# A change to a kernel

A Trainium2 kernel in Tile for eight cores. Each change is traced through the code before it is run; then its result is given, and at the end why.

## The inputs

From the reference program:

~~~python
kernel_name = 'mk_xattn_ffn_d1_seqx_r4_626ebd'
~~~

The reference program's inputs, by name, type and shape, before any split over the cores:

~~~text
x: bfloat16 [2, 512, 512]
ctx_512: bfloat16 [2, 1024, 128]
L0_xattn_Wq: bfloat16 [2048, 512]
L0_xattn_w_kc_q: bfloat16 [16, 128, 384]
L0_xattn_w_kc_kv: bfloat16 [16, 128, 128]
L0_xattn_W_qr: bfloat16 [16, 384, 64]
L0_xattn_W_kr: bfloat16 [16, 128, 64]
L0_xattn_Wo: bfloat16 [512, 2048]
L0_ffn_gate_w: bfloat16 [2048, 512]
L0_ffn_gate_b: bfloat16 [2048]
L0_ffn_val_w: bfloat16 [2048, 512]
L0_ffn_val_b: bfloat16 [2048]
L0_ffn_out_w: bfloat16 [512, 2048]
L0_ffn_out_b: bfloat16 [512]
~~~

## The kernel

This version passes the check below. Parts that the changes do not touch are left out, as marked.

~~~python
import ml_dtypes
import numpy as np
import concourse.bass as bass
import concourse.tile as tile
from concourse import mybir
from concourse.libnrt import PhysicalAddress, logical_to_physical_core_id
from concourse.kernels.custom_comms.operand import get_peer_info
BF = mybir.dt.bfloat16
F8 = mybir.dt.float8e4
F32 = mybir.dt.float32
OP = mybir.AluOpType
AF = mybir.ActivationFunctionType
AX = mybir.AxisListType
ET = mybir.EngineType
HS = ("core_b", "hbm")
ALL = ("core_a", "core_b", "hbm")
ZLO = 1e-20
ZHI = 1e30
GE = (ET.PE, ET.DVE, ET.Activation, ET.Pool, ET.SP)
MAGIC = 12582912.0
GROUP = [list(range(8))]
def input_shard_spec():
# ... lines 23 to 35 left out
def _q_tables():
    inv = (1.0 / 10000.0 ** (np.arange(0, 384, 2, dtype=np.float32) / np.float32(384))).astype(np.float32)
    f = np.arange(512, dtype=np.float32)[:, None] * inv[None, :]
    sin = np.repeat(np.sin(f), 2, axis=-1).T
    cos = np.repeat(np.cos(f), 2, axis=-1).T
    sp = np.concatenate([sin[192:], -sin[:192]], axis=0)
    t = np.stack([cos.reshape(3, 128, 512), sp.reshape(3, 128, 512)])
    return np.ascontiguousarray(t.transpose(2, 1, 0, 3)).astype(ml_dtypes.bfloat16)
def _kv_tables():
    inv = (1.0 / 10000.0 ** (np.arange(0, 128, 2, dtype=np.float32) / np.float32(128))).astype(np.float32)
    f = np.arange(1024, dtype=np.float32)[:, None] * inv[None, :]
    sin = np.repeat(np.sin(f), 2, axis=-1)
    cos = np.repeat(np.cos(f), 2, axis=-1)
    sg = np.concatenate([-sin[:, :64], sin[:, 64:]], axis=1)
    t = np.stack([cos, sg]).reshape(2, 128, 8, 128)
    return np.ascontiguousarray(t.transpose(1, 0, 2, 3)).astype(ml_dtypes.bfloat16)
def _route(arm, r):
    lg = arm.logical - arm.logical % 8 + r
    pa = PhysicalAddress.from_phys(logical_to_physical_core_id(lg, arm.node_id_4), node_id=arm.node_id_4)
    return get_peer_info(arm.pa, pa)
def _some_engines(mask, n, start):
    bits = [i for i in range(16) if mask >> i & 1]
    return sum(1 << bits[(start + k) % len(bits)] for k in range(n))
def kernel(tc: tile.TileContext, ins: dict, outs: list) -> None:
    nc = tc.nc
    V, A, T, G, SP = nc.vector, nc.scalar, nc.tensor, nc.gpsimd, nc.sync
    out = outs[0]
    qtab_d = nc.inline_tensor(_q_tables(), name="qtab")
    kvtab_d = nc.inline_tensor(_kv_tables(), name="kvtab")
    ident_d = nc.inline_tensor(np.eye(128).astype(ml_dtypes.bfloat16), name="identc")
    with (
        tc.tile_pool(name="w", bufs=1) as W,
        tc.tile_pool(name="work", bufs=2) as K,
        tc.tile_pool(name="ptp", bufs=4) as PTP,
        tc.tile_pool(name="ps_s", bufs=3, space=bass.MemoryType.PSUM) as PS,
        tc.tile_pool(name="ps_a", bufs=1, space=bass.MemoryType.PSUM) as PA,
        tc.tile_pool(name="ps_c", bufs=3, space=bass.MemoryType.PSUM) as PC,
        tc.manual_schedule(engines={ET.PE, ET.DVE, ET.Activation, ET.SP, ET.Pool}),
    ):
        xt = W.tile([128, 4, 512], BF, name="xt", tag="e6")
        xr = ins["x"][0, :, :].rearrange("(t p) d -> p t d", p=128)
        ident = W.tile([128, 128], BF, name="ident")
        wq = W.tile([128, 4, 512], BF, name="wq", tag="e7")
        wqs = ins["L0_xattn_Wq"][:, :].rearrange("(h p) d -> p h d", p=128)
        wqr = W.tile([128, 4, 3, 64], BF, name="wqr")
        wkr = W.tile([128, 4, 64], BF, name="wkr")
        wkcq = W.tile([128, 4, 384], BF, name="wkcq")
        wkcqs = ins["L0_xattn_w_kc_q"][:, :, :].rearrange("h k q -> k h q")
        ctx = W.tile([128, 8, 128], BF, name="ctx")
        kvtab = W.tile([128, 2, 8, 128], BF, name="kvtab_s", tag="e8")
        qtab = W.tile([128, 3, 2, 512], BF, name="qtab_s", tag="e1")
        SP.dma_start(out=xt[:, 0, :], in_=xr[:, 0, :])
        A.dma_start(out=xt[:, 1, :], in_=xr[:, 1, :])
        SP.dma_start(out=ident[:], in_=ident_d[:])
        A.dma_start(out=wq[:, 0, :], in_=wqs[:, 0, :])
        SP.dma_start(out=xt[:, 2, :], in_=xr[:, 2, :])
        A.dma_start(out=xt[:, 3, :], in_=xr[:, 3, :])
        SP.dma_start(out=wqr[:], in_=ins["L0_xattn_W_qr"][:, :, :].rearrange("h (p c) r -> p h c r", c=3))
        SP.dma_start(out=wkr[:], in_=ins["L0_xattn_W_kr"][:, :, :].rearrange("h d r -> d h r"))
        SP.dma_start(out=ctx[:], in_=ins["ctx_512"][0, :, :].rearrange("(p b) d -> p b d", p=128))
        SP.dma_start(out=wkcq[:, 0, :], in_=wkcqs[:, 0, :])
        SP.dma_start(out=kvtab[:], in_=kvtab_d[:])
        for c in range(3):
            SP.dma_start(out=qtab[:, c, :, :], in_=qtab_d[:, c, :, :])
        SP.dma_start(out=wq[:, 1:4, :], in_=wqs[:, 1:4, :])
        SP.dma_start(out=wkcq[:, 1:4, :], in_=wkcqs[:, 1:4, :])
        wgv = W.tile([128, 2, 2, 512], BF, name="wgv", tag="e2")
        for i, n in enumerate(("L0_ffn_gate_w", "L0_ffn_val_w")):
            SP.dma_start(out=wgv[:, i, :, :], in_=ins[n][:, :].rearrange("(j p) d -> p j d", p=128))
        wout = W.tile([128, 4, 256], BF, name="wout")
        SP.dma_start(out=wout[:], in_=ins["L0_ffn_out_w"][:, :].rearrange("(o p) h -> p o h", p=128))
        wkv = W.tile([128, 4, 128], BF, name="wkv")
        SP.dma_start(out=wkv[:], in_=ins["L0_xattn_w_kc_kv"][:, :, :].rearrange("h k d -> k h d"))
        wo = W.tile([128, 4, 512], BF, name="wo")
        SP.dma_start(out=wo[:], in_=ins["L0_xattn_Wo"][:, :].rearrange("(o p) h -> p o h", p=128))
        pid = SP.partition_id()
        grp = SP.snap(pid % 4)
        xown = W.tile([128, 512], BF, name="xown")
        SP.dma_start(out=xown[:], in_=ins["x"][0, bass.ds(grp * 128, 128), :])
        gbr = W.tile([2, 2048], BF, name="gbr")
        vb = W.tile([128, 2048], BF, name="vb")
        ob = W.tile([128, 512], BF, name="ob")
        SP.dma_start(out=ob[:], in_=ins["L0_ffn_out_b"][:].unsqueeze(0).partition_broadcast(128))
        SP.dma_start(out=gbr[:], in_=ins["L0_ffn_gate_b"][:].unsqueeze(0).partition_broadcast(2))
        SP.dma_start(out=vb[:], in_=ins["L0_ffn_val_b"][:].unsqueeze(0).partition_broadcast(128))
        negh = W.tile([128, 4], F32, name="negh")
        V.memset(negh[:], -0.5)
        onesf = W.tile([128, 128], F32, name="onesf")
        V.memset(onesf[:], 1.0)
        c128 = W.tile([128, 1], F32, name="c128")
        V.memset(c128[:], 128.0)
        wz = W.tile([128, 512], BF, name="wz")
        V.memset(wz[:], 0.0)
        kvr = W.tile([128, 8, 136], BF, name="kvr")
        G.memset(kvr[:, :, 128:129], 1.0)
        dum = W.tile([128, 1], F32, name="dum")
        A.activation(out=dum[:], in_=negh[:, 0:1], func=AF.Exp)
        def psc(dt=F32):
            return PC.tile([128, 512] if dt == F32 else [128, 1024], dt, tag="c", name="psc")
        def warm(n, m=512, pool=None):
            if pool is None:
                wp = PA.tile([128, 512], F32, tag="av", name="wp")
            else:
                wp = PS.tile([128, 512], F32, tag="sc", name="wp")
            for _ in range(n):
                T.matmul(wp[:, 0:m], lhsT=wz[:, 0:128], rhs=wz[:, 0:m], start=True, stop=True)
        def a4(ap, a=4):
            return ap.rearrange("p (a b) -> p a b", a=a)
        def ecopy(eng, dst, srct):
            if eng is A:
                A.copy(out=dst, in_=srct)
            else:
                V.tensor_copy(out=dst, in_=srct)
        wqT = W.tile([128, 4, 512], BF, name="wqT")
        wqrT = W.tile([128, 2, 448], BF, name="wqrT")
        wkrT = W.tile([128, 2, 128], BF, name="wkrT")
        wfold = W.tile([128, 4, 6, 128], BF, name="wfold")
        woT = W.tile([128, 4, 512], BF, name="woT")
        vo = W.tile([128, 4, 512], BF, name="vo")
        starts = [0, 128, 256, 192, 320, 64]
        def wq_tr(h, eng=None):
            pt = psc(BF)
            for d in range(4):
                T.transpose(pt[:, d * 128 : (d + 1) * 128], wq[:, h, d * 128 : (d + 1) * 128], ident[:])
            if eng is V:
                V.tensor_copy(out=wqT[:, :, h * 128 : (h + 1) * 128], in_=a4(pt[:, 0:512]))
            else:
                A.copy(out=wqT[:, :, h * 128 : (h + 1) * 128], in_=a4(pt[:, 0:512]))
        def rope_tr(p):
            pt = psc(BF)
            for c in range(3):
                for j in range(2):
                    T.transpose(
                        pt[64 * j : 64 * j + 64, c * 128 : (c + 1) * 128], wqr[:, 2 * p + j, c, :], ident[:]
                    )
            T.transpose(
                pt[:, 384:512], wkr[:, 2 * p : 2 * p + 2, :].rearrange("p h r -> p (h r)"), ident[:]
            )
            A.copy(
                out=wqrT[:, p, 0:384].rearrange("p (a c) -> p c a", c=3), in_=a4(pt[:, 0:384], 3)
            )
            A.copy(out=wkrT[:, p, :], in_=pt[:, 384:512])
            A.copy(out=wqrT[:, p, 384:448], in_=wqrT[:, p, 0:64])
        def fold(h, eng):
            lo = 64 * (h % 2)
            for part in range(2):
                pf = psc()
                for c in range(3):
                    s0 = starts[part * 3 + c]
                    T.matmul(
                        pf[:, c * 128 : (c + 1) * 128],
                        lhsT=wqrT[lo : lo + 64, h // 2, s0 : s0 + 128],
                        rhs=wkrT[lo : lo + 64, h // 2, :], start=True, stop=True,
                    )
                dst = wfold[:, h, part * 3 : part * 3 + 3, :]
                if eng is A:
                    A.copy(out=dst, in_=a4(pf[:, 0:384], 3))
                else:
                    V.tensor_copy(out=dst, in_=a4(pf[:, 0:384], 3))
        def vo_tr(h, eng):
            pt = psc(BF)
            for o in range(4):
                T.transpose(pt[:, o * 128 : (o + 1) * 128], wo[:, o, h * 128 : (h + 1) * 128], ident[:])
            ecopy(eng, woT[:, h, :], pt[:, 0:512])
        def vo_mm(h, eng):
            pf = psc()
            T.matmul(pf[:], lhsT=wkv[:, h, :], rhs=woT[:, h, :], start=True, stop=True)
            ecopy(eng, vo[:, h, :], pf[:])
        lnT = W.tile([128, 4, 512], BF, name="lnT")
        qpT = W.tile([128, 4, 512], BF, name="qpT")
        st_q = {}
        def qhk(h):
            pq = psc()
            for d in range(4):
                T.matmul(
                    pq[:], lhsT=wqT[:, d, h * 128 : (h + 1) * 128], rhs=lnT[:, d, :], start=d == 0, stop=d == 3
                )
            qT = K.tile([128, 512], BF, name="qT")
            A.copy(out=qT[:], in_=pq[:])
            st_q["qT"] = qT
            st_q["u"] = K.tile([128, 3, 2, 512], BF, name="u")
        def qbig(h, c):
            pb = psc()
            T.matmul(pb[:], lhsT=wkcq[:, h, c * 128 : (c + 1) * 128], rhs=st_q["qT"][:], start=True, stop=True)
            qb = K.tile([128, 512], BF, name="qb")
            A.copy(out=qb[:], in_=pb[:])
            for k in range(2):
                V.tensor_tensor(out=st_q["u"][:, c, k, :], in0=qb[:], in1=qtab[:, c, k, :], op=OP.mult)
        def qrot(h, cs):
            if 0 in cs:
                st_q["pq2"] = psc()
            pq2 = st_q["pq2"]
            for c in cs:
                for k in range(2):
                    T.matmul(
                        pq2[:], lhsT=wfold[:, h, k * 3 + c, :], rhs=st_q["u"][:, c, k, :],
                        start=k + c == 0, stop=k + c == 3,
                    )
            if 2 in cs:
                V.tensor_copy(out=qpT[:, h, :], in_=pq2[:])
        mv = W.tile([128, 4, 2], F32, name="mv")
        rstd = W.tile([128, 4], F32, name="rstd")
        def ln_stats(t):
            st = K.tile([128, 6], F32, name="st")
            V.bn_stats(out=st[:], in_=xt[:, t, :])
            V.bn_aggr(out=mv[:, t, :], in_=st[:])
            ve = K.tile([128, 1], F32, name="ve")
            V.tensor_scalar(out=ve[:], in0=mv[:, t, 1:2], scalar1=1e-5, scalar2=None, op0=OP.add)
            G.tensor_tensor(out=rstd[:, t : t + 1], in0=ve[:], in1=negh[:, 0:1], op=OP.pow)
        def ln_apply(t):
            ln = K.tile([128, 512], BF, name="ln")
            V.tensor_scalar(
                out=ln[:], in0=xt[:, t, :], scalar1=mv[:, t, 0:1], scalar2=rstd[:, t : t + 1],
                op0=OP.subtract, op1=OP.mult,
            )
            pt = psc(BF)
            for d in range(4):
                T.transpose(pt[:, d * 128 : (d + 1) * 128], ln[:, d * 128 : (d + 1) * 128], ident[:])
            A.copy(out=lnT[:, :, t * 128 : (t + 1) * 128], in_=a4(pt[:, 0:512]))
        pq0 = PS.tile([128, 512], F32, tag="sc", name="pq0")
        def qhk0(t):
            for d in range(4):
                T.matmul(
                    pq0[:, t * 128 : (t + 1) * 128], lhsT=wqT[:, d, 0:128], rhs=lnT[:, d, t * 128 : (t + 1) * 128],
                    start=d == 0, stop=d == 3,
                )
        ln_stats(0)
        ln_stats(1)
        warm(7)
        wq_tr(0)
        ln_apply(0)
        ln_stats(2)
        warm(2)
        ln_apply(1)
        rope_tr(0)
        ln_stats(3)
        qhk0(0)
        warm(1)
        ln_apply(2)
        qhk0(1)
        warm(1)
        ln_apply(3)
        qhk0(2)
        warm(1)
        qhk0(3)
        st_q["qT"] = K.tile([128, 512], BF, name="qT")
        st_q["u"] = K.tile([128, 3, 2, 512], BF, name="u")
        A.copy(out=st_q["qT"][:], in_=pq0[:])
        warm(1)
        fall = [W.tile([128, 8, 256], BF, name="fall%d" % f) for f in range(2)]
        for f in range(2):
            G.memset(fall[f][:], 0.0)
        kt = W.tile([128, 8, 128], BF, name="kt")
        kc = W.tile([128, 8, 128], BF, name="kc")
        V.tensor_tensor(out=kt[:, :, 0:64], in0=ctx[:, :, 64:128], in1=kvtab[:, 1, :, 0:64], op=OP.mult)
        V.tensor_tensor(out=kt[:, :, 64:128], in0=ctx[:, :, 0:64], in1=kvtab[:, 1, :, 64:128], op=OP.mult)
        V.tensor_tensor(out=kc[:], in0=ctx[:], in1=kvtab[:, 0, :, :], op=OP.mult)
        V.tensor_tensor(out=kvr[:, :, 0:128], in0=kc[:], in1=kt[:], op=OP.add)
        kvrT = W.tile([128, 1024], BF, name="kvrT")
        qbig(0, 0)
        qbig(0, 1)
        qbig(0, 2)
        fold(0, A)
        pk = psc(BF)
        for b in range(8):
            T.transpose(pk[:, b * 128 : (b + 1) * 128], kvr[:, b, 0:128], ident[:])
        A.copy(out=kvrT[:, 0:512], in_=pk[:, 0:512])
        A.copy(out=kvrT[:, 512:1024], in_=pk[:, 512:1024])
        qrot(0, (0, 1, 2))
        rope_tr(1)
        wsrc = (wgv[:, 0, :, :], wgv[:, 1, :, :], wout[:, :, :])
        asum = W.tile([128, 3], F32, name="asum")
        hp = W.tile([128, 3], F32, name="hp")
        hn = W.tile([128, 3], F32, name="hn")
        gsc = W.tile([128, 3], F32, name="gsc")
        wgvT = W.tile([128, 2, 4, 256], BF, name="wgvT")
        woutT = W.tile([128, 2, 512], BF, name="woutT")
        wgvA = [W.tile([128, 8, 4, 256], BF, name="wgvA%d" % i) for i in range(2)]
        woutA = W.tile([128, 8, 2, 512], BF, name="woutA")
        def gam_sum(i, eng):
            if eng is A:
                junk = K.tile([128, 1024], BF, name="junk", tag="ka")
                A.activation(
                    out=junk[:], in_=wsrc[i].rearrange("p a b -> p (a b)"), func=AF.Abs,
                    accum_out=asum[:, i : i + 1],
                )
                return
            V.tensor_reduce(
                out=asum[:, i : i + 1], in_=wsrc[i].rearrange("p a b -> p (a b)"), axis=AX.X, op=OP.add,
                apply_absolute_value=True,
            )
        gall = W.tile([16, 8, 3], F32, name="gall")
        def gam_send():
            pg = psc()
            T.matmul(pg[0:16, 0:3], lhsT=onesf[:, 0:16], rhs=asum[:], start=True, stop=True)
            gs = W.tile([16, 3], F32, name="gs")
            V.tensor_copy(out=gs[:], in_=pg[0:16, 0:3])
            with tc.collective(replica_groups=GROUP, shared_outs=[gall[:]], sems=1) as cc:
                inc = cc.remote_dma_broadcast_einops(
                    gall[:], gs[:], remote_sem=cc.sems[0], repeat="R p f -> S p R f"
                )
                cc.wait_inc(cc.sems[0], inc, acquire=[gall[:]])
        def gam_get():
# ... lines 339 to 342 left out
            gam = W.tile([128, 3], F32, name="gam")
# ... lines 344 to 351 left out
        def tern_q(i):
            sf = wsrc[i].rearrange("p a b -> p (a b)")
            lo = K.tile([128, 1024], BF, name="tlo", tag="ka")
            hi = K.tile([128, 1024], BF, name="thi", tag="kc")
            qw = K.tile([128, 1024], BF, name="qw", tag="kb")
            V.tensor_scalar(out=lo[:], in0=sf, scalar1=hn[:, i : i + 1], scalar2=None, op0=OP.is_lt)
            V.tensor_scalar(out=hi[:], in0=sf, scalar1=hp[:, i : i + 1], scalar2=None, op0=OP.is_gt)
            V.tensor_tensor(out=qw[:], in0=hi[:], in1=lo[:], op=OP.subtract)
            st_w[i] = qw
        def tern_t(i):
            qw = st_w[i]
            pt = psc(BF)
# ... lines 364 to 379 left out
        def gather(dst, srct):
            with tc.collective(replica_groups=GROUP, shared_outs=[dst], sems=1) as cc:
                inc = cc.remote_dma_broadcast_einops(dst, srct, remote_sem=cc.sems[0], repeat="R p f -> S p R f")
                cc.wait_inc(cc.sems[0], inc, acquire=[dst])
        def gather_w(i):
            gather(
                wgvA[i][:].rearrange("p r b c -> p r (b c)"), wgvT[:, i, :, :].rearrange("p b c -> p (b c)")
            )
        def gather_o():
            gather(woutA[:].rearrange("p r a b -> p r (a b)"), woutT[:].rearrange("p a b -> p (a b)"))
        ctxT = W.tile([128, 4, 512], BF, name="ctxT")
        part = W.tile([128, 4, 512], BF, name="part")
        zall = W.tile([128, 4, 4], F32, name="zall")
        st_a = {}
        def S(h, lb):
            sc = PS.tile([128, 512], F32, tag="sc", name="sc")
            T.matmul(sc[:], lhsT=kvrT[:, lb * 128 : (lb + 1) * 128], rhs=qpT[:, h, :], start=True, stop=True)
            pe = PTP.tile([128, 512], BF, name="pe")
            A.activation(out=pe[:], in_=sc[:], func=AF.Exp)
            st_a[lb] = pe
        def AV(h, lb):
            if lb == 0:
                st_a["av"] = PA.tile([128, 4, 256], F32, tag="av", name="av")
            av = st_a["av"]
            for sb in range(4):
                T.matmul(
                    av[:, sb, 0:129], lhsT=st_a[lb][:, sb * 128 : (sb + 1) * 128], rhs=kvr[:, lb, 0:129],
                    start=lb == 0 and sb % 2 == 0, stop=lb == 7 and sb % 2 == 1,
                )
        def norm(h):
            av = st_a["av"]
            rz = K.tile([128, 4], F32, name="rz")
            V.reciprocal(out=rz[:], in_=av[:, :, 128])
            cn = K.tile([128, 4, 128], BF, name="cn")
            for f in range(2) if h == 3 else [slice(0, 4)]:
                fs = slice(2 * f, 2 * f + 2) if h == 3 else f
                n = 2 if h == 3 else 4
                V.tensor_tensor(
                    out=cn[:, fs, :], in0=av[:, fs, 0:128],
                    in1=rz[:, fs].unsqueeze(2).broadcast_to([128, n, 128]), op=OP.mult,
                )
            V.tensor_copy(out=zall[:, h, :], in_=av[:, :, 128])
            st_a["cn"] = cn
        def cn_tr(h):
            pt = psc(BF)
            for sb in range(4):
                T.transpose(pt[:, sb * 128 : (sb + 1) * 128], st_a["cn"][:, sb, :], ident[:])
            V.tensor_copy(out=ctxT[:, h, :], in_=pt[:, 0:512])
        def run(fs):
            for f in fs:
                f[0](*f[1:])
        fills = {
            0: {2: [(wq_tr, 1, V), (gam_sum, 0, V), (gam_sum, 1, V)], 4: [(fold, 1, V), (gam_sum, 2, A)],
                9: [(wq_tr, 2), (gam_send,)]},
            1: {2: [(fold, 2, V)], 4: [(gam_get,), (tern_q, 0)], 8: [(tern_t, 0), (gather_w, 0)], 9: [(wq_tr, 3)]},
            2: {2: [(fold, 3, V), (tern_q, 1)], 8: [(tern_t, 1), (gather_w, 1)], 9: [(vo_tr, 0, A)]},
            3: {2: [(vo_mm, 0, V), (vo_tr, 1, A)], 3: [(vo_mm, 1, V), (vo_tr, 2, A), (tern_q, 2)],
                4: [(vo_mm, 2, V), (vo_tr, 3, A)], 5: [(vo_mm, 3, V)], 6: [(tern_t, 2)]},
        }
        pos = []
        def proj(h):
            if not pos:
                pos.extend(PC.tile([128, 512], F32, tag="c", name="po") for _ in range(3))
                pos.append(PS.tile([128, 512], F32, tag="sc", name="po"))
            for sb in range(4):
                T.matmul(
                    pos[sb][:], lhsT=ctxT[:, h, sb * 128 : (sb + 1) * 128], rhs=vo[:, h, :],
                    start=h == 0, stop=h == 3,
                )
        for h in range(4):
            def fill(k):
                run(fills[h].get(k, []))
# ... lines 452 to 497 left out
        zc1 = W.tile([128, 16], F32, name="zc1")
        zc2 = W.tile([128, 16], F32, name="zc2")
        zcn = W.tile([128, 1], F32, name="zcn")
        zflat = zall[:].rearrange("p a b -> p (a b)")
        V.tensor_scalar(out=zc1[:], in0=zflat, scalar1=ZLO, scalar2=None, op0=OP.is_ge)
        V.scalar_tensor_tensor(
            out=zc2[:], in0=zflat, scalar=ZHI, in1=zc1[:], op0=OP.is_le, op1=OP.mult, accum_out=zcn[:]
        )
        warm(3, pool=PS)
        pt = PS.tile([128, 1024], BF, tag="sc", name="pt3")
        for sb in range(4):
            T.transpose(pt[:, sb * 128 : (sb + 1) * 128], st_a["cn"][:, sb, :], ident[:])
        A.copy(out=ctxT[:, 3, 0:256], in_=pt[:, 0:256])
        V.tensor_copy(out=ctxT[:, 3, 256:512], in_=pt[:, 256:512])
        pz = PA.tile([128, 512], F32, tag="av", name="pz")
        T.matmul(pz[0:1, 0:1], lhsT=zcn[:], rhs=onesf[:, 0:1], start=True, stop=True)
        zi = W.tile([1, 1], mybir.dt.int32, name="zi")
        V.tensor_copy(out=zi[:], in_=pz[0:1, 0:1])
        proj(3)
        for sb in range(4):
            ecopy(A if sb % 2 == 0 else V, part[:, sb, :], pos[sb][:])
        good = nc.values_load(zi[0:1, 0:1], engines=GE, min_val=0, max_val=2048)
        with tc.If(good < 2048):
            qf = qpT[:].rearrange("p h s -> p (h s)")
            cf = ctxT[:].rearrange("p h s -> p (h s)")
            with tc.For_i(0, 16, 1) as it:
                off = it * 128
                m2 = K.tile([128, 2], F32, name="m2")
                nm = K.tile([128, 1], F32, name="nm")
                scs = []
                for f in range(2):
                    sc = PS.tile([128, 512], F32, tag="sc", name="scf")
                    T.matmul(
                        sc[:], lhsT=qf[:, bass.ds(off, 128)], rhs=kvrT[:, 512 * f : 512 * f + 512],
                        start=True, stop=True,
                    )
                    V.tensor_reduce(out=m2[:, f : f + 1], in_=sc[:], axis=AX.X, op=OP.max)
# ... lines 535 to 537 left out
                pf = K.tile([128, 1024], BF, name="pf", tag="ka")
# ... lines 539 to 543 left out
                pfT = K.tile([128, 1024], BF, name="pfT", tag="kb")
# ... lines 545 to 551 left out
                rzf = K.tile([128, 1], F32, name="rzf")
                V.reciprocal(out=rzf[:], in_=avf[:, 128:129])
                cnf = K.tile([128, 128], BF, name="cnf")
# ... lines 555 to 566 left out
        recv = W.tile([128, 4, 512], BF, name="recv", tag="e6")
        with tc.collective(replica_groups=GROUP, shared_outs=[recv[:]], sems=1, stream="p") as cc:
            for arm in tc.SwitchCoreId([ET.Pool], n=128):
# ... lines 570 to 572 left out
                for j in range(4):
                    pi = _route(arm, base + j)
                    trs.append(
                        bass.RemoteDMATransfer(
                            dma_engine_mask=_some_engines(pi.peer_dma_mask, 4, 4 * j),
                            srcs=[part[:, j, :]],
                            dsts=[bass.Dst(recv[:, r % 4, :], rid=pi.peer_routing_id, pnc=pi.peer_pid,
                                           write_sem=cc.sems[0].sem)],
# ... lines 581 to 584 left out
        gather_o()
        A.activation(out=dum[:], in_=negh[:, 0:1], func=AF.Silu)
        xs = psc()
        T.matmul(xs[:], lhsT=ident[:], rhs=xown[:], start=True, stop=False)
        warm(14)
        for j in range(4):
            T.matmul(xs[:], lhsT=ident[:], rhs=recv[:, j, :], start=False, stop=j == 3)
        st2 = W.tile([128, 6], F32, name="st2")
        mv2 = W.tile([128, 2], F32, name="mv2")
        V.bn_stats(out=st2[:], in_=xs[:])
        V.bn_aggr(out=mv2[:], in_=st2[:])
        ve2 = W.tile([128, 1], F32, name="ve2")
        rs2 = W.tile([128, 1], F32, name="rs2")
        rl2 = W.tile([128, 1], F32, name="rl2")
        r127 = W.tile([128, 1], F32, name="r127")
        V.tensor_scalar(out=ve2[:], in0=mv2[:, 1:2], scalar1=1e-5, scalar2=None, op0=OP.add)
        G.tensor_tensor(out=rs2[:], in0=ve2[:], in1=negh[:, 0:1], op=OP.pow)
        G.tensor_scalar(out=rl2[:], in0=rs2[:], scalar1=127.0 * 1e5, scalar2=None, op0=OP.mult)
        xc = W.tile([128, 512], F32, name="xc", tag="e5")
        V.tensor_scalar(out=xc[:], in0=xs[:], scalar1=mv2[:, 0:1], scalar2=None, op0=OP.subtract)
        mx = W.tile([128, 1], F32, name="mx")
        V.tensor_reduce(out=mx[:], in_=xc[:], axis=AX.X, op=OP.max, apply_absolute_value=True)
        imx = W.tile([128, 1], F32, name="imx")
        V.reciprocal(out=imx[:], in_=mx[:])
        sx = W.tile([128, 1], F32, name="sx")
        V.tensor_scalar(out=sx[:], in0=imx[:], scalar1=127.0, scalar2=rl2[:], op0=OP.mult, op1=OP.min)
        warm(17)
        xq = W.tile([128, 512], BF, name="xq")
        xq1 = W.tile([128, 512], F32, name="xq1", tag="e4")
        xqT = W.tile([128, 4, 128], BF, name="xqT")
        xb = W.tile([128, 512], F32, name="xb", tag="e8")
        sls = [slice(0, 256), slice(256, 512)]
        for sl in sls:
            V.tensor_scalar(out=xq1[:, sl], in0=xc[:, sl], scalar1=sx[:], scalar2=127.0, op0=OP.mult, op1=OP.min)
        for sl in sls:
            V.tensor_scalar(out=xq1[:, sl], in0=xq1[:, sl], scalar1=-128.0, scalar2=MAGIC, op0=OP.max, op1=OP.add)
        for sl in sls:
            V.tensor_scalar(out=xq[:, sl], in0=xq1[:, sl], scalar1=MAGIC, scalar2=None, op0=OP.subtract)
        gx = W.tile([128, 1], F32, name="gx")
        V.tensor_scalar(out=gx[:], in0=mx[:], scalar1=rs2[:], scalar2=1e-5, op0=OP.mult, op1=OP.max)
        sgv = W.tile([128, 2], F32, name="sgv")
        V.tensor_scalar(out=sgv[:], in0=gsc[:, 0:2], scalar1=gx[:], scalar2=None, op0=OP.mult)
        for f in range(2):
            pt = psc(BF)
            for d in range(2):
                T.transpose(
                    pt[:, d * 128 : (d + 1) * 128], xq[:, f * 256 + d * 128 : f * 256 + (d + 1) * 128], ident[:]
                )
            A.copy(out=xqT[:, 2 * f : 2 * f + 2, :].rearrange("p a b -> p (a b)"), in_=pt[:, 0:256])
        warm(2)
        isg = W.tile([128, 1], F32, name="isg")
        V.reciprocal(out=isg[:], in_=sgv[:, 0:1])
        hl = W.tile([128, 2], BF, name="hl")
        V.tensor_copy(out=hl[:, 0:1], in_=isg[:])
        V.tensor_tensor(out=hl[:, 1:2], in0=isg[:], in1=hl[:, 0:1], op=OP.subtract)
        hlT = W.tile([2, 128], BF, name="hlT")
        hh = W.tile([128, 4, 512], F32, name="hh", tag="e1")
        hm = W.tile([128, 5], F32, name="hm")
        for c in range(4):
            ga = PS.tile([128, 512], F32, tag="sc", name="ga")
            va = psc()
            for d in range(4):
                T.matmul(va[:], lhsT=xqT[:, d, :], rhs=wgvA[1][:, 2 * c : 2 * c + 2, d, :], start=d == 0, stop=d == 3)
            if c == 0:
                ph = psc(BF)
                T.transpose(ph[0:2, 0:128], hl[:], ident[:])
                V.tensor_copy(out=hlT[:], in_=ph[0:2, 0:128])
            for d in range(4):
                T.matmul(ga[:], lhsT=xqT[:, d, :], rhs=wgvA[0][:, 2 * c : 2 * c + 2, d, :], start=d == 0, stop=False)
            T.matmul(ga[:], lhsT=hlT[:], rhs=gbr[:, c * 512 : (c + 1) * 512], start=False, stop=True)
            g2 = K.tile([128, 512], F32, name="g2", tag="kb")
            v1 = K.tile([128, 512], F32, name="v1", tag="kc")
            V.scalar_tensor_tensor(
                out=v1[:], in0=va[:], scalar=sgv[:, 1:2], in1=vb[:, c * 512 : (c + 1) * 512],
                op0=OP.mult, op1=OP.add,
            )
            if c == 0:
                V.tensor_tensor(out=xb[:], in0=xs[:], in1=ob[:], op=OP.add)
            for sl, k in ([(slice(0, 512), c)] if c < 3 else [(sls[0], 3), (sls[1], 4)]):
                A.activation(out=g2[:, sl], in_=ga[:, sl], func=AF.Silu, scale=sgv[:, 0:1])
                V.tensor_tensor(out=hh[:, c, sl], in0=g2[:, sl], in1=v1[:, sl], op=OP.mult)
                V.tensor_reduce(
                    out=hm[:, k : k + 1], in_=hh[:, c, sl], axis=AX.X, op=OP.max, apply_absolute_value=True
                )
        mh = W.tile([128, 1], F32, name="mh")
        V.tensor_reduce(out=mh[:], in_=hm[:], axis=AX.X, op=OP.max)
        imh = W.tile([128, 1], F32, name="imh")
        V.reciprocal(out=imh[:], in_=mh[:])
        sh = W.tile([128, 1], F32, name="sh")
        V.tensor_scalar(out=sh[:], in0=imh[:], scalar1=127.0, scalar2=127.0 * 1e5, op0=OP.mult, op1=OP.min)
        warm(18)
        hqT = W.tile([128, 16, 128], BF, name="hqT")
        po = PA.tile([128, 2, 512], F32, tag="av", name="po2")
        q1 = [K.tile([128, 512], F32, name="q1", tag=("ka", "kb", "kb", "kc")[c]) for c in range(4)]
        hq = [K.tile([128, 512], BF, name="hq", tag=("qT", "qT", "qb", "qb")[c]) for c in range(4)]
        pts = {}
        def q_r(c):
            A.activation(out=q1[c][:], in_=hh[:, c, :], func=AF.Relu, scale=sh[:], bias=c128[:])
        def q_v(c):
            if c == 0:
                V.tensor_scalar(out=q1[0][:], in0=hh[:, 0, :], scalar1=sh[:], scalar2=127.0, op0=OP.mult, op1=OP.min)
                V.tensor_scalar(out=q1[0][:], in0=q1[0][:], scalar1=-128.0, scalar2=MAGIC, op0=OP.max, op1=OP.add)
                V.tensor_scalar(out=hq[0][:], in0=q1[0][:], scalar1=MAGIC, scalar2=None, op0=OP.subtract)
            else:
                V.tensor_scalar(out=q1[c][:], in0=q1[c][:], scalar1=255.0, scalar2=MAGIC, op0=OP.min, op1=OP.add)
                V.tensor_scalar(
                    out=hq[c][:], in0=q1[c][:], scalar1=MAGIC + 128.0, scalar2=None, op0=OP.subtract
                )
        def q_t(c):
            pts[c] = psc(BF)
            for j in range(4):
                T.transpose(pts[c][:, j * 128 : (j + 1) * 128], hq[c][:, j * 128 : (j + 1) * 128], ident[:])
        def q_e(c, eng):
            dst = hqT[:, 4 * c : 4 * c + 4, :].rearrange("p a b -> p (a b)")
            if eng is A:
                A.copy(out=dst, in_=pts[c][:, 0:512])
            else:
                V.tensor_copy(out=dst, in_=pts[c][:, 0:512])
        def q_m(c):
            for f in range(2):
                for j in range(4):
                    k = 4 * c + j
                    T.matmul(
                        po[:, f, 0:256], lhsT=hqT[:, k, :], rhs=woutA[:, k // 2, k % 2, 256 * f : 256 * f + 256],
                        start=k == 0, stop=k == 15,
                    )
        q_r(1)
        q_r(2)
        q_v(0)
        q_t(0)
        warm(2, pool=PS)
        q_e(0, A)
        q_v(1)
        q_t(1)
        q_m(0)
        warm(1, pool=PS)
        q_r(3)
        q_v(2)
        q_e(1, V)
        q_t(2)
        q_m(1)
        warm(1, pool=PS)
        q_e(2, A)
        q_v(3)
        q_t(3)
        q_m(2)
        q_e(3, V)
        q_m(3)
        so = W.tile([128, 1], F32, name="so")
        V.tensor_scalar(out=so[:], in0=mh[:], scalar1=1e-5, scalar2=gsc[:, 2:3], op0=OP.max, op1=OP.mult)
        fin = W.tile([128, 2, 256], BF, name="fin")
        oview = out[:, :, :].rearrange("b (g p) d -> p (b g) d", p=128)
        for f in range(2):
            V.scalar_tensor_tensor(
                out=fin[:, f, :], in0=po[:, f, 0:256], scalar=so[:], in1=xb[:, 256 * f : 256 * f + 256],
                op0=OP.mult, op1=OP.add,
            )
        with tc.collective(
            replica_groups=GROUP, shared_outs=[fall[0][:], fall[1][:]], sems=2, stream="f"
        ) as cc:
            for arm in tc.SwitchCoreId([ET.Pool], n=128):
# ... lines 746 to 753 left out
                if r == 0:
                    for f in range(2):
                        cc.wait_inc(cc.sems[f], 64, acquire=[fall[f][:]])
        for f in range(2):
            (SP if f == 0 else A).dma_start(out=oview[:, :, 256 * f : 256 * f + 256], in_=fall[f][:])
~~~

## The check

Each version is built for the chip and then run in the instruction-level simulator with its race detector on. The run must end, and the outputs must be finite and agree with the reference within bounds. A version can fail by a data race, a semaphore race, a deadlock, NaN or inf, wrong values, a read of memory that it has not written, or a refusal by the build. The simulator fills memory that was never written with NaN and refuses most reads of bytes that still belong to an earlier tile. Tile gives a tile its slot at its first write; tiles of one tag take their slots in the order in which the code first writes them, while other ready work may be reordered; a deadlock over slots is found when the kernel is built.

## Change 1, to the kernel above

~~~diff
--- before.py
+++ after.py
@@ -86,15 +86,15 @@
         qtab = W.tile([128, 3, 2, 512], BF, name="qtab_s", tag="e1")
         SP.dma_start(out=xt[:, 0, :], in_=xr[:, 0, :])
         A.dma_start(out=xt[:, 1, :], in_=xr[:, 1, :])
-        SP.dma_start(out=ident[:], in_=ident_d[:])
-        A.dma_start(out=wq[:, 0, :], in_=wqs[:, 0, :])
+        SP.dma_start(out=wq[:, 0, :], in_=wqs[:, 0, :])
+        A.dma_start(out=ident[:], in_=ident_d[:])
         SP.dma_start(out=xt[:, 2, :], in_=xr[:, 2, :])
         A.dma_start(out=xt[:, 3, :], in_=xr[:, 3, :])
+        SP.dma_start(out=ctx[:], in_=ins["ctx_512"][0, :, :].rearrange("(p b) d -> p b d", p=128))
         SP.dma_start(out=wqr[:], in_=ins["L0_xattn_W_qr"][:, :, :].rearrange("h (p c) r -> p h c r", c=3))
         SP.dma_start(out=wkr[:], in_=ins["L0_xattn_W_kr"][:, :, :].rearrange("h d r -> d h r"))
-        SP.dma_start(out=ctx[:], in_=ins["ctx_512"][0, :, :].rearrange("(p b) d -> p b d", p=128))
+        SP.dma_start(out=kvtab[:], in_=kvtab_d[:])
         SP.dma_start(out=wkcq[:, 0, :], in_=wkcqs[:, 0, :])
-        SP.dma_start(out=kvtab[:], in_=kvtab_d[:])
         for c in range(3):
             SP.dma_start(out=qtab[:, c, :, :], in_=qtab_d[:, c, :, :])
         SP.dma_start(out=wq[:, 1:4, :], in_=wqs[:, 1:4, :])
@@ -146,6 +146,8 @@
                 A.copy(out=dst, in_=srct)
             else:
                 V.tensor_copy(out=dst, in_=srct)
+        wqc = W.tile([128, 4, 512], BF, name="wqc", tag="e5")
+        wqm = W.tile([128, 4], F32, name="wqm")
         wqT = W.tile([128, 4, 512], BF, name="wqT")
         wqrT = W.tile([128, 2, 448], BF, name="wqrT")
         wkrT = W.tile([128, 2, 128], BF, name="wkrT")
@@ -156,7 +158,7 @@
         def wq_tr(h, eng=None):
             pt = psc(BF)
             for d in range(4):
-                T.transpose(pt[:, d * 128 : (d + 1) * 128], wq[:, h, d * 128 : (d + 1) * 128], ident[:])
+                T.transpose(pt[:, d * 128 : (d + 1) * 128], wqc[:, h, d * 128 : (d + 1) * 128], ident[:])
             if eng is V:
                 V.tensor_copy(out=wqT[:, :, h * 128 : (h + 1) * 128], in_=a4(pt[:, 0:512]))
             else:
@@ -232,25 +234,31 @@
                         start=k + c == 0, stop=k + c == 3,
                     )
             if 2 in cs:
-                V.tensor_copy(out=qpT[:, h, :], in_=pq2[:])
+                V.tensor_tensor(out=qpT[:, h, :], in0=pq2[:], in1=rbc[:], op=OP.mult)
         mv = W.tile([128, 4, 2], F32, name="mv")
+        ve = W.tile([128, 4], F32, name="ve")
         rstd = W.tile([128, 4], F32, name="rstd")
+        rbc = W.tile([128, 512], F32, name="rbc")
+        identf = W.tile([128, 128], F32, name="identf")
         def ln_stats(t):
             st = K.tile([128, 6], F32, name="st")
             V.bn_stats(out=st[:], in_=xt[:, t, :])
             V.bn_aggr(out=mv[:, t, :], in_=st[:])
-            ve = K.tile([128, 1], F32, name="ve")
-            V.tensor_scalar(out=ve[:], in0=mv[:, t, 1:2], scalar1=1e-5, scalar2=None, op0=OP.add)
-            G.tensor_tensor(out=rstd[:, t : t + 1], in0=ve[:], in1=negh[:, 0:1], op=OP.pow)
-        def ln_apply(t):
-            ln = K.tile([128, 512], BF, name="ln")
-            V.tensor_scalar(
-                out=ln[:], in0=xt[:, t, :], scalar1=mv[:, t, 0:1], scalar2=rstd[:, t : t + 1],
-                op0=OP.subtract, op1=OP.mult,
-            )
+        def ln_rstd():
+            V.tensor_scalar(out=ve[:], in0=mv[:, :, 1], scalar1=1e-5, scalar2=None, op0=OP.add)
+            G.tensor_tensor(out=rstd[:], in0=ve[:], in1=negh[:], op=OP.pow)
+        def ln_bcast():
+            pr = psc()
+            for t in range(4):
+                T.matmul(
+                    pr[:, t * 128 : (t + 1) * 128], lhsT=rstd[:, t : t + 1].broadcast_to([128, 128]), rhs=identf[:],
+                    start=True, stop=True,
+                )
+            A.copy(out=rbc[:], in_=pr[:])
+        def x_tr(t):
             pt = psc(BF)
             for d in range(4):
-                T.transpose(pt[:, d * 128 : (d + 1) * 128], ln[:, d * 128 : (d + 1) * 128], ident[:])
+                T.transpose(pt[:, d * 128 : (d + 1) * 128], xt[:, t, d * 128 : (d + 1) * 128], ident[:])
             A.copy(out=lnT[:, :, t * 128 : (t + 1) * 128], in_=a4(pt[:, 0:512]))
         pq0 = PS.tile([128, 512], F32, tag="sc", name="pq0")
         def qhk0(t):
@@ -259,34 +267,37 @@
                     pq0[:, t * 128 : (t + 1) * 128], lhsT=wqT[:, d, 0:128], rhs=lnT[:, d, t * 128 : (t + 1) * 128],
                     start=d == 0, stop=d == 3,
                 )
+        warm(4)
         ln_stats(0)
         ln_stats(1)
-        warm(7)
+        stw = K.tile([128, 6], F32, name="st")
+        mvw = W.tile([128, 2], F32, name="mvw")
+        V.bn_stats(out=stw[:], in_=wq[:, 0, :])
+        V.bn_aggr(out=mvw[:], in_=stw[:])
+        V.tensor_scalar(out=wqc[:, 0, :], in0=wq[:, 0, :], scalar1=mvw[:, 0:1], scalar2=None, op0=OP.subtract)
+        V.tensor_copy(out=identf[:], in_=ident[:])
+        ln_stats(2)
+        ln_stats(3)
+        ln_rstd()
+        fall = [W.tile([128, 8, 256], BF, name="fall%d" % f) for f in range(2)]
+        G.memset(fall[0][:], 0.0)
+        kt = W.tile([128, 8, 128], BF, name="kt")
+        kc = W.tile([128, 8, 128], BF, name="kc")
+        x_tr(0)
+        x_tr(1)
+        warm(1)
+        x_tr(2)
         wq_tr(0)
-        ln_apply(0)
-        ln_stats(2)
-        warm(2)
-        ln_apply(1)
-        rope_tr(0)
-        ln_stats(3)
         qhk0(0)
-        warm(1)
-        ln_apply(2)
         qhk0(1)
-        warm(1)
-        ln_apply(3)
+        x_tr(3)
         qhk0(2)
-        warm(1)
         qhk0(3)
         st_q["qT"] = K.tile([128, 512], BF, name="qT")
         st_q["u"] = K.tile([128, 3, 2, 512], BF, name="u")
         A.copy(out=st_q["qT"][:], in_=pq0[:])
-        warm(1)
-        fall = [W.tile([128, 8, 256], BF, name="fall%d" % f) for f in range(2)]
-        for f in range(2):
-            G.memset(fall[f][:], 0.0)
-        kt = W.tile([128, 8, 128], BF, name="kt")
-        kc = W.tile([128, 8, 128], BF, name="kc")
+        rope_tr(0)
+        fold(0, A)
         V.tensor_tensor(out=kt[:, :, 0:64], in0=ctx[:, :, 64:128], in1=kvtab[:, 1, :, 0:64], op=OP.mult)
         V.tensor_tensor(out=kt[:, :, 64:128], in0=ctx[:, :, 0:64], in1=kvtab[:, 1, :, 64:128], op=OP.mult)
         V.tensor_tensor(out=kc[:], in0=ctx[:], in1=kvtab[:, 0, :, :], op=OP.mult)
@@ -295,7 +306,7 @@
         qbig(0, 0)
         qbig(0, 1)
         qbig(0, 2)
-        fold(0, A)
+        ln_bcast()
         pk = psc(BF)
         for b in range(8):
             T.transpose(pk[:, b * 128 : (b + 1) * 128], kvr[:, b, 0:128], ident[:])
@@ -303,6 +314,17 @@
         A.copy(out=kvrT[:, 512:1024], in_=pk[:, 512:1024])
         qrot(0, (0, 1, 2))
         rope_tr(1)
+        def wq_center(h):
+            junk = K.tile([128, 1024], BF, name="junk", tag="ka")
+            A.activation(out=junk[:, 0:512], in_=wq[:, h, :], func=AF.Identity, accum_out=wqm[:, h : h + 1])
+            G.tensor_scalar(
+                out=wqm[:, h : h + 1], in0=wqm[:, h : h + 1], scalar1=1.0 / 512, scalar2=None, op0=OP.mult
+            )
+            G.tensor_scalar(
+                out=wqc[:, h, :], in0=wq[:, h, :], scalar1=wqm[:, h : h + 1], scalar2=None, op0=OP.subtract
+            )
+        wq_center(1)
+        G.memset(fall[1][:], 0.0)
         wsrc = (wgv[:, 0, :, :], wgv[:, 1, :, :], wout[:, :, :])
         asum = W.tile([128, 3], F32, name="asum")
         hp = W.tile([128, 3], F32, name="hp")
@@ -429,9 +451,9 @@
             for f in fs:
                 f[0](*f[1:])
         fills = {
-            0: {2: [(wq_tr, 1, V), (gam_sum, 0, V), (gam_sum, 1, V)], 4: [(fold, 1, V), (gam_sum, 2, A)],
+            0: {2: [(wq_tr, 1, V), (wq_center, 2), (gam_sum, 0, V), (gam_sum, 1, V)], 4: [(fold, 1, V), (gam_sum, 2, A)],
                 9: [(wq_tr, 2), (gam_send,)]},
-            1: {2: [(fold, 2, V)], 4: [(gam_get,), (tern_q, 0)], 8: [(tern_t, 0), (gather_w, 0)], 9: [(wq_tr, 3)]},
+            1: {2: [(fold, 2, V), (wq_center, 3)], 4: [(gam_get,), (tern_q, 0)], 8: [(tern_t, 0), (gather_w, 0)], 9: [(wq_tr, 3)]},
             2: {2: [(fold, 3, V), (tern_q, 1)], 8: [(tern_t, 1), (gather_w, 1)], 9: [(vo_tr, 0, A)]},
             3: {2: [(vo_mm, 0, V), (vo_tr, 1, A)], 3: [(vo_mm, 1, V), (vo_tr, 2, A), (tern_q, 2)],
                 4: [(vo_mm, 2, V), (vo_tr, 3, A)], 5: [(vo_mm, 3, V)], 6: [(tern_t, 2)]},
@@ -503,19 +525,22 @@
         V.scalar_tensor_tensor(
             out=zc2[:], in0=zflat, scalar=ZHI, in1=zc1[:], op0=OP.is_le, op1=OP.mult, accum_out=zcn[:]
         )
-        warm(3, pool=PS)
-        pt = PS.tile([128, 1024], BF, tag="sc", name="pt3")
-        for sb in range(4):
-            T.transpose(pt[:, sb * 128 : (sb + 1) * 128], st_a["cn"][:, sb, :], ident[:])
-        A.copy(out=ctxT[:, 3, 0:256], in_=pt[:, 0:256])
-        V.tensor_copy(out=ctxT[:, 3, 256:512], in_=pt[:, 256:512])
+        for f in range(2):
+            warm(2 - f, pool=PS)
+            pt = PS.tile([128, 1024], BF, tag="sc", name="pt3")
+            for k in range(2):
+                T.transpose(pt[:, k * 128 : (k + 1) * 128], st_a["cn"][:, 2 * f + k, :], ident[:])
+            ecopy((A, V)[f], ctxT[:, 3, 256 * f : 256 * f + 256], pt[:, 0:256])
         pz = PA.tile([128, 512], F32, tag="av", name="pz")
         T.matmul(pz[0:1, 0:1], lhsT=zcn[:], rhs=onesf[:, 0:1], start=True, stop=True)
         zi = W.tile([1, 1], mybir.dt.int32, name="zi")
         V.tensor_copy(out=zi[:], in_=pz[0:1, 0:1])
         proj(3)
-        for sb in range(4):
-            ecopy(A if sb % 2 == 0 else V, part[:, sb, :], pos[sb][:])
+        ecopy(A, part[:, 0, :], pos[0][:])
+        ecopy(V, part[:, 1, :], pos[1][:])
+        ecopy(A, part[:, 2, :], pos[2][:])
+        ecopy(V, part[:, 3, 0:256], pos[3][:, 0:256])
+        ecopy(A, part[:, 3, 256:512], pos[3][:, 256:512])
         good = nc.values_load(zi[0:1, 0:1], engines=GE, min_val=0, max_val=2048)
         with tc.If(good < 2048):
             qf = qpT[:].rearrange("p h s -> p (h s)")
@@ -586,7 +611,7 @@
         A.activation(out=dum[:], in_=negh[:, 0:1], func=AF.Silu)
         xs = psc()
         T.matmul(xs[:], lhsT=ident[:], rhs=xown[:], start=True, stop=False)
-        warm(14)
+        warm(10)
         for j in range(4):
             T.matmul(xs[:], lhsT=ident[:], rhs=recv[:, j, :], start=False, stop=j == 3)
         st2 = W.tile([128, 6], F32, name="st2")
@@ -640,39 +665,47 @@
         hlT = W.tile([2, 128], BF, name="hlT")
         hh = W.tile([128, 4, 512], F32, name="hh", tag="e1")
         hm = W.tile([128, 5], F32, name="hm")
-        for c in range(4):
+        hf = hh[:].rearrange("p a b -> p (a b)")
+        for c, (c0, w) in enumerate(((0, 512), (512, 512), (1024, 512), (1536, 256), (1792, 256))):
+            cs = slice(c0, c0 + w)
             ga = PS.tile([128, 512], F32, tag="sc", name="ga")
             va = psc()
-            for d in range(4):
-                T.matmul(va[:], lhsT=xqT[:, d, :], rhs=wgvA[1][:, 2 * c : 2 * c + 2, d, :], start=d == 0, stop=d == 3)
+            def wsl(i, d):
+                if w == 512:
+                    return wgvA[i][:, 2 * c : 2 * c + 2, d, :]
+                return wgvA[i][:, c0 // 256, d, :]
+            def val_mm():
+                for d in range(4):
+                    T.matmul(va[:, 0:w], lhsT=xqT[:, d, :], rhs=wsl(1, d), start=d == 0, stop=d == 3)
             if c == 0:
+                val_mm()
                 ph = psc(BF)
                 T.transpose(ph[0:2, 0:128], hl[:], ident[:])
                 V.tensor_copy(out=hlT[:], in_=ph[0:2, 0:128])
             for d in range(4):
-                T.matmul(ga[:], lhsT=xqT[:, d, :], rhs=wgvA[0][:, 2 * c : 2 * c + 2, d, :], start=d == 0, stop=False)
-            T.matmul(ga[:], lhsT=hlT[:], rhs=gbr[:, c * 512 : (c + 1) * 512], start=False, stop=True)
+                T.matmul(ga[:, 0:w], lhsT=xqT[:, d, :], rhs=wsl(0, d), start=d == 0, stop=False)
+            T.matmul(ga[:, 0:w], lhsT=hlT[:], rhs=gbr[:, cs], start=False, stop=True)
+            if c > 0:
+                val_mm()
             g2 = K.tile([128, 512], F32, name="g2", tag="kb")
             v1 = K.tile([128, 512], F32, name="v1", tag="kc")
+            A.activation(out=g2[:, 0:w], in_=ga[:, 0:w], func=AF.Silu, scale=sgv[:, 0:1])
             V.scalar_tensor_tensor(
-                out=v1[:], in0=va[:], scalar=sgv[:, 1:2], in1=vb[:, c * 512 : (c + 1) * 512],
-                op0=OP.mult, op1=OP.add,
+                out=v1[:, 0:w], in0=va[:, 0:w], scalar=sgv[:, 1:2], in1=vb[:, cs], op0=OP.mult, op1=OP.add
             )
             if c == 0:
                 V.tensor_tensor(out=xb[:], in0=xs[:], in1=ob[:], op=OP.add)
-            for sl, k in ([(slice(0, 512), c)] if c < 3 else [(sls[0], 3), (sls[1], 4)]):
-                A.activation(out=g2[:, sl], in_=ga[:, sl], func=AF.Silu, scale=sgv[:, 0:1])
-                V.tensor_tensor(out=hh[:, c, sl], in0=g2[:, sl], in1=v1[:, sl], op=OP.mult)
-                V.tensor_reduce(
-                    out=hm[:, k : k + 1], in_=hh[:, c, sl], axis=AX.X, op=OP.max, apply_absolute_value=True
-                )
+            V.tensor_tensor(out=hf[:, cs], in0=g2[:, 0:w], in1=v1[:, 0:w], op=OP.mult)
+            V.tensor_reduce(
+                out=hm[:, c : c + 1], in_=hf[:, cs], axis=AX.X, op=OP.max, apply_absolute_value=True
+            )
         mh = W.tile([128, 1], F32, name="mh")
         V.tensor_reduce(out=mh[:], in_=hm[:], axis=AX.X, op=OP.max)
         imh = W.tile([128, 1], F32, name="imh")
         V.reciprocal(out=imh[:], in_=mh[:])
         sh = W.tile([128, 1], F32, name="sh")
         V.tensor_scalar(out=sh[:], in0=imh[:], scalar1=127.0, scalar2=127.0 * 1e5, op0=OP.mult, op1=OP.min)
-        warm(18)
+        warm(10)
         hqT = W.tile([128, 16, 128], BF, name="hqT")
         po = PA.tile([128, 2, 512], F32, tag="av", name="po2")
         q1 = [K.tile([128, 512], F32, name="q1", tag=("ka", "kb", "kb", "kc")[c]) for c in range(4)]
@@ -682,9 +715,16 @@
             A.activation(out=q1[c][:], in_=hh[:, c, :], func=AF.Relu, scale=sh[:], bias=c128[:])
         def q_v(c):
             if c == 0:
-                V.tensor_scalar(out=q1[0][:], in0=hh[:, 0, :], scalar1=sh[:], scalar2=127.0, op0=OP.mult, op1=OP.min)
-                V.tensor_scalar(out=q1[0][:], in0=q1[0][:], scalar1=-128.0, scalar2=MAGIC, op0=OP.max, op1=OP.add)
-                V.tensor_scalar(out=hq[0][:], in0=q1[0][:], scalar1=MAGIC, scalar2=None, op0=OP.subtract)
+                for sl in sls:
+                    V.tensor_scalar(
+                        out=q1[0][:, sl], in0=hh[:, 0, sl], scalar1=sh[:], scalar2=127.0, op0=OP.mult, op1=OP.min
+                    )
+                for sl in sls:
+                    V.tensor_scalar(
+                        out=q1[0][:, sl], in0=q1[0][:, sl], scalar1=-128.0, scalar2=MAGIC, op0=OP.max, op1=OP.add
+                    )
+                for sl in sls:
+                    V.tensor_scalar(out=hq[0][:, sl], in0=q1[0][:, sl], scalar1=MAGIC, scalar2=None, op0=OP.subtract)
             else:
                 V.tensor_scalar(out=q1[c][:], in0=q1[c][:], scalar1=255.0, scalar2=MAGIC, op0=OP.min, op1=OP.add)
                 V.tensor_scalar(
@@ -711,19 +751,20 @@
         q_r(1)
         q_r(2)
         q_v(0)
-        q_t(0)
-        warm(2, pool=PS)
-        q_e(0, A)
+        for f in range(2):
+            pts[0] = psc(BF)
+            for j in range(2):
+                T.transpose(pts[0][:, j * 128 : (j + 1) * 128], hq[0][:, 256 * f + j * 128 : 256 * f + (j + 1) * 128],
+                            ident[:])
+            ecopy(A, hqT[:, 2 * f : 2 * f + 2, :].rearrange("p a b -> p (a b)"), pts[0][:, 0:256])
         q_v(1)
+        q_m(0)
         q_t(1)
-        q_m(0)
-        warm(1, pool=PS)
         q_r(3)
+        q_e(1, V)
         q_v(2)
-        q_e(1, V)
         q_t(2)
         q_m(1)
-        warm(1, pool=PS)
         q_e(2, A)
         q_v(3)
         q_t(3)
~~~

### Trace

1. Hunks in order.
- Loads: `ident` and `wq[:, 0, :]` swap queues; `ctx` and `kvtab` move earlier.
- New `wqc` (W, tag "e5", 4096 B per partition) and `wqm`; `wq_tr` reads `wqc`.
- `qrot` multiplies by `rbc`; `ve`, `rbc`, `identf` are new in W; K tiles `ve` and `ln` go.
- `ln_apply` becomes `x_tr`, `ln_rstd`, `ln_bcast`; the prologue is reordered; the `fall` memsets are split.
- `wq_center(h)` is added and put into `fills`.
- `pt3` splits into two PS tiles; the `part` copies are re-split.
- `warm` counts shrink; the FFN loop gets five chunks; `q_v(0)`, the transposes of chunk 0 and the q order change.

2. Is centering Wq the same mathematics? `wqs` is "(h p) d -> p h d", so each partition holds one output row over d. `mvw[:, 0:1]` is the mean over 512 d of that row. The sum over d of (W - mean W)·x equals the sum of W·(x - mean x), so the mean part of the layer norm is reproduced. `x_tr` then puts raw x transposed into `lnT`, an exact bf16 move; only `wqc` is rounded, where before `ln` was. The remaining factor rstd belongs to a column s, with s = t*128 + p from "(t p) d -> p t d".

3. Does the factor arrive on the right column? In `ln_bcast`, out[m, n] = sum over k of rstd[k, t]·identf[k, n] = rstd[n, t], stored at column t*128 + n. Both operands are fp32; the stationary operand repeats one element per partition with step 0 in the free dimension, and partitions still come from dim 0. The rope step multiplies `qb` by tables and contracts over rows, so a column factor passes through. Columns 0, 128 and 511 receive rstd[0,0], rstd[0,1], rstd[127,3]. All heads go through `qrot`, and the fallback also reads the scaled `qpT`. The values agree up to rounding.

4. Who writes `rstd`, `identf`, `rbc` first? The four `ln_stats` fill `mv[:, 0..3, :]`; `ln_rstd` reads `mv[:, :, 1]`, a [128,4] view, adds 1e-5 into `ve`, and the pow uses `negh[:]`, which is [128,4] and memset whole. `identf` is copied from `ident` before `ln_bcast`. `A.copy(out=rbc[:], in_=pr[:])` covers 512 columns, all four blocks of `pr` having been written. `ln_bcast()` precedes `qrot(0, ...)`. In `qrot` one input is PSUM `pq2` and the other SBUF `rbc`, so only one PSUM tensor input is used, which VectorE is allowed.

5. Is every `wqc` slice written before its transpose? Slice 0: V subtract, then `wq_tr(0)`. Slice 1: `wq_center(1)` before the head loop, `wq_tr` 1 at head 0, k=2. Slice 2: centered in the same fill after that, transposed at k=9. Slice 3: centered at head 1 k=2, transposed at k=9. The column of `wqm` for each h is written by `accum_out` before GpSimd scales it. GpSimd touches only SBUF there. The Trainium skill's GPSIMD page warns that consecutive Pool instructions do not order different cores; here the second reads the same partitions of `wqm` that the first wrote, so each core reads its own data, and Tile tracks the dependence besides. The mean is sum/512, matching `bn_aggr`'s. `junk` is written in columns 0:512 and never read.

6. Does tag "e5" block anything? It holds `wqc`, then `xc`. The last printed read of `wqc` is `wq_tr(3)` at head 1; `xc` is first written by V after the exchange of `recv`. That V write needs an old PE read, with no path back. Whether left-out lines use "e5" is not printed. The tag grows by 2048 B, `rbc` adds 2048 B and `identf` 512 B, while two `ln` slots return 2048 B; the total cannot be formed.

7. PSUM slots in the prologue. PS, PA and PC take 3 + 2 + 3 banks, unchanged. `pq0` keeps one PS slot while x transposes rotate through three PC slots, each released by its A copy. `qhk0(t)` runs each block's four matmuls to the end before the next start, so the bank-wide clear of the bits hits only finished blocks. `qhk0(2)` and `qhk0(3)` come after `x_tr(2)` and `x_tr(3)`. A executes in code order: three `lnT` copies, `wqT`, the fourth `lnT` copy, `qT`, rope, fold, `qb`, `rbc`, `kvrT`; each waits only on earlier code. `wfold` head 0 is ready before `qrot`.

8. Does the `pt3` split exhaust PS? `pos` holds three PC slots and one PS slot, so two PS slots serve wp, pt3, wp, pt3. The third tile can take the first wp's slot, whose last access is a matmul; the fourth waits at most on the copy of the first pt3, earlier in code on A. Transposes write columns 0:256 of each and copies read exactly those. For f=1 the source index is 2 and 3 and the destination 256:512, as before.

9. `part[:, 3]` is read out of one bank `pos[3]` by V (0:256) and A (256:512). Could they collide? Both touch one tile and one bank; Tile serializes any same-bank pair of two engines, so the reads are ordered. Together they write all 512 columns.

10. `fall[1]` is zeroed later. Its memset still stands well before the final collective on Pool, whose `shared_outs` names it. Closed by that listing.

11. FFN chunks. c=0: c0=0, ranks 0:2. c=2: c0=1024, ranks 4:6. c=3: c0=1536, w=256, rank 6. c=4: c0=1792, rank 7. `wsl` and `val_mm` are called inside their own iteration, so late binding is harmless. `gbr[:, cs]` and `vb[:, cs]` match; `hf[:, cs]` covers 0..2047; `hm` columns 0..4 are all written, one per chunk. Slots at c=0: `xs`, `va`, `ph` fill PC's three; `ph` is freed by the `hlT` copy and `xs` by the `xb` add. c=1's `va` takes a freed one. `g2` is now written before `v1`, but in separate tags.

12. Quantization tail. `q1[1]` and `q1[2]` take the "kb" slots after `g2` of chunks 3 and 4 are multiplied away. `pts[0]` is made twice, each half freed by an A copy to `hqT[:, 0:2]` and `[:, 2:4]`; the transposes take `hq[0]` at 0, 128, 256, 384. `q_m(0)` follows both copies, `q_m(1)` follows `q_e(1, V)`. `po` takes PA after `warm(10)`; no later warm uses PA, so the slot is not contested. Its two halves f lie in separate banks, so interleaved groups do not clear each other's bits. In the halved `q_v(0)` each pass covers both slices before the next.

13. Weighing: no read precedes its writer, no slot cycle shows, and the reformulated norm is algebraically equal. The riskiest new access is the step-0 fp32 stationary read of `rstd` feeding `rbc`, closed by the derivation in step 3 and by `ln_bcast()` standing before `qrot(0, (0, 1, 2))`. Residual doubt lies in space, the hidden users of "e5" and rounding. The forecast is a pass.

Verdict before the run: it passes the check (chance of passing: 86 in 100).

### Result

The version was refused by the build.

~~~text
ValueError: Not enough space for pool "ptp" with 4 kb per partition, max_allocated=0 in MemoryType.SB. There was 3.8125 kb per partition left
Pool allocated at kernel.py:86
~~~

## Trying a fix

The message says that pool "ptp" needs 4 kb per partition, its four bf16 `pe` tiles of 1024 B, and 3.8125 kb is left: 192 B short. `W` and `K` take their space first. The change adds `rbc` (2048 B), `identf` (512 B), the small `wqm`, `mvw` and `ve`, and `wqc` of 4096 B under "e5", likely 2048 B more than `xc` needed there; dropping two `ln` slots returns only 2048 B. These additions in `W`, the larger "e5" among them, thus set the refusal off. A repair has to free at least 192 B without dropping the new norm. `identf` has the shortest life: written in the prologue, last read in `ln_bcast()`. Tag "e4" already holds 2048 B for `xq1`, first written in the FFN. `rbc` lives through every `qrot`, so it is a worse candidate.

~~~diff
--- before.py
+++ after.py
@@ -240,5 +240,5 @@
         rstd = W.tile([128, 4], F32, name="rstd")
         rbc = W.tile([128, 512], F32, name="rbc")
-        identf = W.tile([128, 128], F32, name="identf")
+        identf = W.tile([128, 128], F32, name="identf", tag="e4")
         def ln_stats(t):
             st = K.tile([128, 6], F32, name="st")
~~~

Sharing "e4" frees 512 B, so 3904 B becomes 4416 B against 4096 B needed, with 320 B to spare. `identf` is written before every other printed user of the tag, and its only reader, `ln_bcast()`, waits for nothing later, so no slot cycle should arise. Left-out users of "e4" would likely be first written later too. The remaining risk is a runtime or scheduling fault which the refusal hid, since the changed version has not run yet. Chance of passing: 84 in 100.

The patched version passed the check.

The build accepts the layout and the run passes, so 512 B were enough; the patched version was not run on a chip. The patch cures the fault and keeps every part of the change. `xq1` now has to wait for `ln_bcast()`, which it follows through the data anyway. "`identf` has the shortest life" is false: `mvw` is last read before `identf` is written. That "e4" has no harmful left-out user was a guess.

## Why change 1 failed

The rule is that all SBUF pools open at the same time must fit together into one partition's usable bytes: the message shows it, and the Trainium skill's SBUF page gives about 208 KiB. Before the change, about 2400 B likely stayed free after `ptp`, if "e5" then held 2048 B. The net growth of 2592 B, small tiles rounded up to 32 B and the freed `ve` slots counted, exceeds that room.

On a chip. The build refuses this version, so no program exists and nothing reaches a chip.

The trace in hindsight. Step 6 went wrong: it listed the growth, then wrote "the total cannot be formed" and closed the place; step 13 kept only "Residual doubt lies in space". The printed tiles already reach the limit. With 32 B rounding, `w` comes to 177376 B, and `work` to 2 × 15776 = 31552 B, together 208928 B. Adding `ptp`'s 4096 B gives 213024 B, 32 B above 208 KiB (212992 B). Left-out lines can only add; if the limit is exactly 208 KiB, the room that the message reports implies 160 B more there. The skill's figure is approximate, so a sum this close called for a refusal forecast.

Step 6's partial figures are right but omit `wqm`, `mvw` and the two versions of `ve`, a net 32 B. It assumed without checking that a 2.5 KiB growth had room. The deciding steps 2 to 5 and 7 to 12, on values, order and PSUM slots, hold on recount, and the patched version passes with those lines.

To carry over. When a change adds tiles or buffers to a pool, or puts a larger tile on a shared tag, add up every printed pool slot in bytes with its rounding. Unprinted tiles only raise the total, so a printed sum already at the limit makes a refusal the likelier outcome.
